# A change to a kernel

A Trainium2 kernel in raw Bass. Each change is traced through the code before it is run; then its result is given, and at the end why.

## The inputs

From the reference program:

~~~python
kernel_name = 'mk_adj_ffn_d1_adj_r2_a4f6fe'
~~~

The reference program's inputs, by name, type and shape:

~~~text
x: float32 [32, 256, 128]
adj: float32 [256, 256]
L0_gnn_W1: float32 [256, 128]
L0_gnn_b1: float32 [256]
L0_gnn_g1: float32 [256]
L0_gnn_be1: float32 [256]
L0_gnn_W2: float32 [128, 256]
L0_gnn_b2: float32 [128]
L0_gnn_g2: float32 [128]
L0_gnn_be2: float32 [128]
L0_ffn_Wg: float32 [128, 8]
L0_ffn_bg: float32 [8]
L0_ffn_W1: float32 [8, 128, 256]
L0_ffn_b1: float32 [8, 256]
L0_ffn_W2: float32 [8, 256, 128]
L0_ffn_b2: float32 [8, 128]
~~~

## The kernel

This version passes the check below. Parts that the changes do not touch are left out, as marked.

~~~python
from contextlib import ExitStack
import concourse.bass as bass
from concourse import mybir
F32 = mybir.dt.float32
F32R = mybir.dt.float32r
BF16 = mybir.dt.bfloat16
U32 = mybir.dt.uint32
ALU = mybir.AluOpType
ACT = mybir.ActivationFunctionType
AX_X = mybir.AxisListType.X
P = 128
EPS = 1e-5
def from_zero(value):
    return max(value, 0) if isinstance(value, int) else value
def held(engine, register, value):
    if isinstance(value, int):
        return value
    engine.reg_mov(register, value)
    return register
def gnn_moe_program(nc, x, adj, gw1, gb1, gg1, gbe1, gw2, gb2, gg2, gbe2, wg, bg, fw1, fb1, fw2, fb2, out):
    B, N, D = x.shape
    H = gw1.shape[0]
    E, _, FH = fw1.shape
    KT = N // P
    HT = H // P
    FT = FH // P
    BG = 2
    G = B // BG
    T = BG * N
    J = T // P
    PAIRS = G // 2
    LOADS = 8
# ... lines 33 to 35 left out
    with ExitStack() as ctx:
        def sb(name, shape, dt):
            return ctx.enter_context(nc.sbuf_tensor(name, shape, dt))
        def sem(name):
            return ctx.enter_context(nc.semaphore(name))
# ... lines 41 to 44 left out
        ident = sb("ident", [P, P], F32)
# ... lines 46 to 50 left out
        adj_sb = sb("adj_sb", [P, KT, N], F32)
# ... lines 52 to 58 left out
        NV = 3 * HT + 3 + E * FT + E
        vec_rows = sb("vec_rows", [P, P], F32)
        vec = sb("vec", [P, P], F32)
# ... lines 62 to 67 left out
        def column(name, k=0):
            return vec[:, names[name] + k:names[name] + k + 1]
        gw1_raw = sb("gw1_raw", [P, HT, D], F32)
        gw2_raw = sb("gw2_raw", [P, H], F32)
        gw_t = sb("gw_t", [P, 2 * HT, P], F32)
# ... lines 73 to 82 left out
        def w1(part, e, f):
            return part[:, e * FH + f * P:e * FH + (f + 1) * P]
        def w2(part, e, f):
            at = W1C + (e * FT + f) * D
            return part[:, at:at + D]
        phase_buf = sb("phase_buf", [P, 4 * T], F32)
        xln = phase_buf[:, 0:2 * T].rearrange("p (u j d) -> p u j d", u=2, j=J)
# ... lines 90 to 92 left out
        x_mv = sb("x_mv", [P, 2, J, 2], F32)
        x_var = sb("x_var", [P, 2, J], F32)
        x_rstd = sb("x_rstd", [P, 2, J], F32)
# ... lines 96 to 101 left out
        bn_scale = sb("bn_scale", [P, HT + 1], F32)
        bn_shift = sb("bn_shift", [P, HT + 1], F32)
        bn_mean_scaled = sb("bn_mean_scaled", [P, HT + 1], F32)
        at = 0
        def carve(count):
            nonlocal at
            at += count
            assert at <= G * T
            return spare[:, at - count:at]
        y_norm = carve(T)
        x_norm = carve(T).rearrange("p (j d) -> p j d", j=J)
# ... lines 113 to 126 left out
        mask_dram = nc.dram_tensor("mask_dram", (2, E * J, P), BF16).ap()
        psum = ctx.enter_context(nc.psum_tensor("psum", [P, 8, T], F32))
        agg_ps = psum[:, 0:2, :]
        h1_ps = psum[:, 2:6, :].rearrange("p (u k) t -> p u k t", u=2)
# ... lines 131 to 134 left out
        work_b = psum[:, 7, :]
# ... lines 136 to 138 left out
        vec_loaded = sem("vec_loaded")
        gw_loaded = sem("gw_loaded")
        fw_loaded = sem("fw_loaded")
        x_load = [sem(f"x_load{i}") for i in range(LOADS)]
        x_loaded = sem("x_loaded")
# ... lines 144 to 147 left out
        adj_scaled = sem("adj_scaled")
        adj_turned = sem("adj_turned")
        a_t_ready = sem("a_t_ready")
        weights_turned = sem("weights_turned")
        weights_ready = sem("weights_ready")
        wg_split = sem("wg_split")
        fw_split = sem("fw_split")
        ln_stats_step = sem("ln_stats_step")
        ln_mv_ready = sem("ln_mv_ready")
        ln_var_step = sem("ln_var_step")
        ln_rstd_ready = sem("ln_rstd_ready")
        xln_ready = sem("xln_ready")
        agg_done = sem("agg_done")
# ... lines 161 to 168 left out
        bn_ready = sem("bn_ready")
# ... lines 170 to 173 left out
        y_normed = sem("y_normed")
        y_turned = sem("y_turned")
        x2_ready = sem("x2_ready")
        x_normed = sem("x_normed")
        xt_done = sem("xt_done")
        xt_hi_ready = sem("xt_hi_ready")
        xt_lo_ready = sem("xt_lo_ready")
        gate_done = sem("gate_done")
        gate_step = sem("gate_step")
        mask_ready = sem("mask_ready")
        mask_turned = sem("mask_turned")
        mask_t_ready = sem("mask_t_ready")
# ... lines 186 to 195 left out
        out_ready = sem("out_ready")
        out_stored = [sem(f"out_stored{u}") for u in range(2)]
        block = ctx.enter_context(nc.Block())
        def group_tiles(g):
            return x_sb[:, bass.ds(g * J, J), :]
        def group_columns(buf, g):
            return buf[:, bass.ds(g * T, T)]
        @block.sync
        def _(sp):
            wait_count = ctx.enter_context(sp.register("wait_count"))
            sp.dma_start(adj_sb[:], adj.rearrange("(p k) m -> p k m", k=KT)).then_inc(adj_loaded, 16)
            per = B // LOADS
            def load_x(i):
                sp.dma_start(x_sb[:, i * per * KT:(i + 1) * per * KT, :].rearrange("p (b k) d -> p b (k d)", k=KT),
                             x_rows[:, i * per:(i + 1) * per, :]).then_inc(x_load[i], 16)
            load_x(0)
            sp.wait_ge(vec_zeroed, 1)
            for name, source in (("gb1", gb1), ("gg1", gg1), ("gbe1", gbe1), ("gb2", gb2), ("gg2", gg2), ("gbe2", gbe2)):
                rows = source.shape[0] // P
                sp.dma_start(vec_rows[names[name]:names[name] + rows, :],
                             source.rearrange("(k p) -> k p", p=P)).then_inc(vec_loaded, 16)
            sp.dma_start(vec_rows[names["fb1"]:names["fb1"] + E * FT, :],
                         fb1.rearrange("e (f p) -> (e f) p", p=P)).then_inc(vec_loaded, 16)
            sp.dma_start(vec_rows[names["fb2"]:names["fb2"] + E, :], fb2).then_inc(vec_loaded, 16)
            sp.dma_start(gw1_raw[:], gw1.rearrange("(k p) d -> p k d", p=P)).then_inc(gw_loaded, 16)
            sp.dma_start(gw2_raw[:], gw2).then_inc(gw_loaded, 16)
            for i in range(1, LOADS):
                load_x(i)
            sp.dma_start(wg_raw[:], wg).then_inc(fw_loaded, 16)
            sp.dma_start(bg_sb[:], bg.unsqueeze(0).to_broadcast([P, E])).then_inc(fw_loaded, 16)
            sp.dma_start(fw_raw[:, 0:W1C].rearrange("p (e h) -> p e h", e=E),
                         fw1.rearrange("e d h -> d e h")).then_inc(fw_loaded, 16)
            sp.dma_start(fw_raw[:, W1C:W1C + W2C].rearrange("p (e f d) -> p e f d", e=E, f=FT),
                         fw2.rearrange("e (f p) d -> p e f d", p=P)).then_inc(fw_loaded, 16)
            for i in range(LOADS):
                sp.wait_ge(x_load[i], 16)
                sp.sem_inc(x_loaded, G // LOADS)
            def spread_mask(g, i, u):
                sp.wait_ge(mask_t_ready, g + 1)
                sp.dma_start(mask_dram[u], mask_t[:]).then_inc(mask_stored, 16)
                settled = held(sp, wait_count, g * 16 + 16)
                sp.wait_ge(vec_zeroed, 1)
                sp.wait_ge(mask_stored, settled)
                sp.wait_ge(masked, from_zero((g - 1) * E))
                sp.dma_start(mask_bc[:, u].rearrange("p e t -> p (e t)"),
                             mask_dram[u].rearrange("r q -> (r q)").unsqueeze(0).to_broadcast([P, E * T])
                             ).then_inc(mask_loaded[u], 16)
            def store_out(g, u):
                settled = held(sp, wait_count, g + 1)
                sp.wait_ge(vec_zeroed, 1)
                sp.wait_ge(out_ready, settled)
                sp.dma_start(out_rows[:, bass.ds(g * BG, BG), :],
                             out_sb[:, u].rearrange("p (b k) d -> p b (k d)", k=KT)).then_inc(out_stored[u], 16)
            sp.wait_ge(fw_split, 4)
            spread_mask(0, 0, 0)
            def turn(i, first=False, last=False):
                for u in range(2):
                    g = i * 2 + u
                    if not (first and u == 0):
                        store_out(g - 1, 1 - u)
                    if not (last and u == 1):
                        spread_mask(g + 1, i, 1 - u)
# ... lines 258 to 265 left out
        def _(pool):
            wait_count = ctx.enter_context(pool.register("wait_count"))
            steps = 0
            def const(ins):
                nonlocal steps
                steps += 1
                ins.then_inc(const_ready, 1)
# ... lines 273 to 287 left out
            pool.wait_ge(const_ready, steps)
            pool.wait_ge(deg_ready, 1)
            pool.tensor_tensor(dinv[:], deg[:], minus_half[:, 0:KT], ALU.pow).then_inc(dinv_ready, 1)
            def layer_norm_rstd(n, u):
                settled = held(pool, wait_count, n + 1)
                pool.wait_ge(vec_zeroed, 1)
                pool.wait_ge(ln_mv_ready, settled)
                pool.tensor_scalar(x_var[:, u], x_mv[:, u, :, 1], EPS, None, ALU.add).then_inc(ln_var_step, 1)
                pool.wait_ge(ln_var_step, n + 1)
                pool.tensor_tensor(x_rstd[:, u], x_var[:, u], minus_half[:], ALU.pow).then_inc(ln_rstd_ready, 1)
            def batch_norm_rstd(at, mean_var, count, done):
                pool.wait_ge(bn_mv_ready, done)
                pool.tensor_scalar(bn_var[:, at:at + count], mean_var, EPS, None, ALU.add).then_inc(bn_var_step, 1)
                pool.wait_ge(bn_var_step, done)
                pool.tensor_tensor(bn_rstd[:, at:at + count], bn_var[:, at:at + count], minus_half[:, 0:count],
                                   ALU.pow).then_inc(bn_rstd_ready, 1)
            with pool.Fori(0, PAIRS) as i:
                for u in range(2):
                    layer_norm_rstd(i * 2 + u, u)
            batch_norm_rstd(0, h_mv[:, :, 1], HT, 1)
            pool.wait_ge(fw_loaded, 64)
            for a, b in ((0, W1C), (W1C, W1C + W2C)):
                pool.tensor_copy(fw_hi[:, a:b], fw_raw[:, a:b]).then_inc(fw_split, 1)
            pool.wait_ge(fw_split, 2)
            for a, b in ((0, W1C), (W1C, W1C + W2C)):
                pool.tensor_tensor(fw_lo[:, a:b], fw_raw[:, a:b], fw_hi[:, a:b].bitcast(F32),
                                   ALU.subtract).then_inc(fw_split, 1)
            batch_norm_rstd(HT, y_mv[:, 1:2], 1, 2)
            layer_norm_rstd(G, 0)
            def turn(i, last=False):
                for u in range(2):
                    g = i * 2 + u
                    for e in range(E):
                        if e == 2 and not (last and u == 1):
                            layer_norm_rstd(g + 1 + G, 1 - u)
                        if e >= 1:
                            pool.wait_ge(masked, g * E + e + 1)
                            pool.wait_ge(added, from_zero(g * (E - 1) + e - 1))
                            pool.tensor_tensor(ffn_sum[:, u], ffn_sum[:, u], y_masked[:, e % 2],
                                               ALU.add).then_inc(added, 1)
            turn(0)
            with pool.Fori(1, PAIRS - 1) as i:
# ... lines 330 to 332 left out
        def _(act):
            def evacuate_hidden(g, u):
                act.wait_ge(h1_done, g + 1)
                for k in range(HT):
                    act.activation(group_columns(h1[:, k, :], g), h1_ps[:, u, k, :], ACT.Identity,
                                   bias=column("gb1", k)).then_inc(h1_ready, 1)
            def evacuate_aggregate(g, u):
                act.wait_ge(agg_done, g + 1)
                act.copy(agg_t[:, u], agg_ps[:, u]).then_inc(agg_copied, 1)
            act.wait_ge(weights_ready, 2)
            evacuate_aggregate(0, 0)
            evacuate_aggregate(1, 1)
            evacuate_hidden(0, 0)
# ... lines 346 to 349 left out
            evacuate_hidden(G - 1, 1)
            act.wait_ge(bn_ready, 1)
            def relu(i):
                for u in range(2):
                    g = i * 2 + u
                    act.wait_ge(y_done, from_zero(g - 1))
                    for k in range(HT):
                        act.activation(h_relu[:, u, k, :], group_columns(h1[:, k, :], g), ACT.Relu,
                                       bias=bn_shift[:, k:k + 1], scale=bn_scale[:, k:k + 1]).then_inc(relu_done, 1)
            relu(0)
            with act.Fori(1, PAIRS) as i:
                relu(i)
            def split_hi_x(n, u):
                act.wait_ge(xt_done, n + 1)
                act.copy(xt_hi[:, u], work_b).then_inc(xt_hi_ready, 1)
            split_hi_x(0, 0)
            def turn(i, last=False):
                for u in range(2):
                    g = i * 2 + u
                    for e in range(E):
                        q = g * E + e
                        r = e % 2
                        for f in range(FT):
                            act.wait_ge(up_done, q * FT + f + 1)
                            if f == 0:
                                act.wait_ge(lo_done, from_zero(q - 1))
                            act.activation(hid[:, r, f, :], hid_ps[:, r, f, :], ACT.Gelu,
                                           bias=column("fb1", e * FT + f)).then_inc(gelu_done, 1)
                        act.wait_ge(gelu_done, (q + 1) * FT)
                        act.wait_ge(down_done, from_zero(q - 1))
                        act.copy(hid_hi[:, r], hid[:, r]).then_inc(hi_done, 1)
                        if e == 4 and not (last and u == 1):
                            split_hi_x(g + 1, 1 - u)
            turn(0)
            with act.Fori(1, PAIRS - 1) as i:
# ... lines 385 to 387 left out
        def _(dve):
            wait_count = ctx.enter_context(dve.register("wait_count"))
            dve.wait_ge(const_ready, 5)
            dve.wait_ge(adj_loaded, 16)
            dve.tensor_tensor(adj_sb[:], adj_sb[:], eye[:], ALU.add).then_inc(adj_step, 1)
            dve.wait_ge(adj_step, 1)
            dve.tensor_reduce(row_sum[:], adj_sb[:], AX_X, ALU.add).then_inc(adj_step, 1)
            dve.tensor_tensor(eye_adj[:], adj_sb[:], eye[:], ALU.mult).then_inc(adj_step, 1)
            dve.wait_ge(adj_step, 3)
            dve.tensor_reduce(diag[:], eye_adj[:], AX_X, ALU.add).then_inc(adj_step, 1)
            dve.wait_ge(col_sum_done, 1)
            dve.tensor_tensor(deg[:], work_a[:, 0:KT], row_sum[:], ALU.add).then_inc(adj_step, 1)
            dve.wait_ge(adj_step, 5)
            dve.tensor_tensor(deg[:], deg[:], diag[:], ALU.subtract).then_inc(deg_ready, 1)
            dve.wait_ge(weights_turned, 1)
            dve.tensor_copy(vec[:], h1_ps[:, 0, 0, 0:P]).then_inc(weights_ready, 1)
            dve.wait_ge(weights_turned, 2)
            dve.tensor_copy(gw_t[:], h1_ps[:, 0, 1, :].rearrange("p (c q) -> p c q", q=P)).then_inc(weights_ready, 1)
            def layer_norm_stats(g, n, u):
                tiles = group_tiles(g)
                for j in range(J):
                    ins = dve.bn_stats(x_stats[:, u, j, :], tiles[:, j, :])
                ins.then_inc(ln_stats_step, 1)
                settled = held(dve, wait_count, n + 1)
                dve.wait_ge(vec_zeroed, 1)
                dve.wait_ge(ln_stats_step, settled)
                for j in range(J):
                    ins = dve.bn_aggr(x_mv[:, u, j, :], x_stats[:, u, j, :])
                ins.then_inc(ln_mv_ready, 1)
            def layer_norm_apply(target, g, n, u, ready):
                dve.wait_ge(ln_rstd_ready, n + 1)
                tiles = group_tiles(g)
                for j in range(J):
                    ins = dve.tensor_scalar(target[:, j, :], tiles[:, j, :], x_mv[:, u, j, 0:1],
                                            x_rstd[:, u, j:j + 1], ALU.subtract, ALU.mult)
                ins.then_inc(ready, 1)
            def hidden_stats(g):
                settled = held(dve, wait_count, g * HT + HT)
                dve.wait_ge(vec_zeroed, 1)
                dve.wait_ge(h1_ready, settled)
                for k in range(HT):
                    ins = dve.bn_stats(h_stats[:, k, bass.ds(g, 1), :].rearrange("p a s -> p (a s)"),
                                       group_columns(h1[:, k, :], g))
                ins.then_inc(h1_counted, 1)
            dve.wait_ge(x_loaded, 1)
            layer_norm_stats(0, 0, 0)
            dve.wait_ge(dinv_ready, 1)
            for k in range(KT):
                dve.tensor_scalar(adj_sb[:, k, :], adj_sb[:, k, :], dinv[:, k:k + 1], None,
                                  ALU.mult).then_inc(adj_scaled, 1)
            dve.wait_ge(adj_turned, 1)
            for k in range(KT):
                dve.tensor_scalar(a_t[:, k, :], work_b[:, k * N:(k + 1) * N], dinv[:, k:k + 1], None,
                                  ALU.mult).then_inc(a_t_ready, 1)
            def gnn_turn(i, first=False, last=False):
                for u in range(2):
                    g = i * 2 + u
                    if not (last and u == 1):
                        settled = held(dve, wait_count, g + 2)
                        dve.wait_ge(vec_zeroed, 1)
                        dve.wait_ge(x_loaded, settled)
                        layer_norm_stats(g + 1, g + 1, 1 - u)
                    dve.wait_ge(agg_done, from_zero(g - 1))
                    layer_norm_apply(xln[:, u], g, g, u, xln_ready)
                    if not (first and u == 0):
                        hidden_stats(g - 1)
            gnn_turn(0, first=True)
            with dve.Fori(1, PAIRS - 1) as i:
                gnn_turn(i)
            gnn_turn(PAIRS - 1, last=True)
            hidden_stats(G - 1)
            def batch_norm(at, count, mean, gamma, beta, done):
                dve.wait_ge(bn_rstd_ready, done)
                c = slice(at, at + count)
                dve.tensor_tensor(bn_scale[:, c], bn_rstd[:, c], gamma, ALU.mult).then_inc(bn_step, 1)
                dve.wait_ge(bn_step, from_zero(2 * done - 1))
                dve.tensor_tensor(bn_mean_scaled[:, c], mean, bn_scale[:, c], ALU.mult).then_inc(bn_step, 1)
                dve.wait_ge(bn_step, 2 * done)
                dve.tensor_tensor(bn_shift[:, c], beta, bn_mean_scaled[:, c], ALU.subtract).then_inc(bn_ready, 1)
            dve.wait_ge(h1_counted, G)
            for k in range(HT):
# ... lines 469 to 476 left out
            with dve.Fori(0, PAIRS) as i:
                for u in range(2):
                    g = i * 2 + u
                    dve.wait_ge(y_done, g + 1)
                    dve.tensor_scalar(group_columns(y, g), y_ps[:, u], column("gb2"), None,
                                      ALU.add).then_inc(y_ready, 1)
                    settled = held(dve, wait_count, g + 1)
                    dve.wait_ge(vec_zeroed, 1)
                    dve.wait_ge(y_ready, settled)
                    dve.bn_stats(y_stats[:, bass.ds(g, 1), :].rearrange("p a s -> p (a s)"),
                                 group_columns(y, g)).then_inc(y_counted, 1)
            dve.wait_ge(y_counted, G)
            dve.bn_aggr(y_mv[:], y_stats[:].rearrange("p g s -> p (g s)")).then_inc(bn_mv_ready, 1)
            batch_norm(HT, 1, y_mv[:, 0:1], column("gg2"), column("gbe2"), 2)
            dve.wait_ge(bn_ready, 2)
            def norm_y(n):
                dve.wait_ge(y_turned, from_zero(n))
                dve.tensor_scalar(y_norm, group_columns(y, n), bn_scale[:, HT:HT + 1], bn_shift[:, HT:HT + 1],
                                  ALU.mult, ALU.add).then_inc(y_normed, 1)
            def add_residual(n, u):
                dve.wait_ge(y_turned, n + 1)
                tiles = group_tiles(n)
                dve.tensor_tensor(tiles, work_a.rearrange("p (j d) -> p j d", j=J), tiles, ALU.add).then_inc(x2_ready, 1)
                settled = held(dve, wait_count, n + 1)
                dve.wait_ge(vec_zeroed, 1)
                dve.wait_ge(x2_ready, settled)
                layer_norm_stats(n, n + G, u)
            def norm_x(n, u):
                dve.wait_ge(xt_done, from_zero(n))
                layer_norm_apply(x_norm, n, n + G, u, x_normed)
            def split_lo_x(n, u):
                dve.wait_ge(xt_hi_ready, n + 1)
                dve.tensor_tensor(xt_lo[:, u], work_b, xt_hi[:, u].bitcast(F32), ALU.subtract).then_inc(xt_lo_ready, 1)
            def pick_experts(n):
                dve.wait_ge(gate_done, n + 1)
                bias = bg_sb[:].unsqueeze(1).to_broadcast([P, J, E])
                dve.tensor_tensor(gate[:], work_a[:, 0:J * E].rearrange("p (j e) -> p j e", j=J), bias,
                                  ALU.add).then_inc(gate_step, 1)
                settled = held(dve, wait_count, n * 4 + 1)
                dve.wait_ge(vec_zeroed, 1)
                dve.wait_ge(gate_step, settled)
                for j in range(J):
                    ins = dve.max(gate_max[:, j, :], gate[:, j, :])
                ins.then_inc(gate_step, 1)
                settled = held(dve, wait_count, n * 4 + 2)
                dve.wait_ge(vec_zeroed, 1)
                dve.wait_ge(gate_step, settled)
                for j in range(J):
                    ins = dve.max_index(gate_idx[:, j, :], gate_max[:, j, :], gate[:, j, :])
                ins.then_inc(gate_step, 1)
                dve.wait_ge(gate_step, n * 4 + 3)
                for k in range(2):
                    ins = dve.tensor_tensor(picked[:, k], expert_number[:],
                                            gate_idx[:, :, k:k + 1].to_broadcast([P, J, E]), ALU.is_equal)
                ins.then_inc(gate_step, 1)
                dve.wait_ge(gate_step, n * 4 + 4)
                dve.wait_ge(mask_turned, from_zero(n))
                dve.tensor_tensor(mask[:].rearrange("p e j -> p j e"), picked[:, 0], picked[:, 1],
                                  ALU.add).then_inc(mask_ready, 1)
            def copy_mask(n):
                dve.wait_ge(mask_turned, n + 1)
                dve.wait_ge(mask_stored, from_zero(n * 16))
                dve.tensor_copy(mask_t[:], work_b[0:E * J, 0:P]).then_inc(mask_t_ready, 1)
            def mask_expert(g, e, i, u):
                q = g * E + e
                dve.wait_ge(down_done, q + 1)
                if e == 0:
                    dve.wait_ge(mask_loaded[u], i * 16 + 16)
                    dve.wait_ge(sum_turned, from_zero(g - 1))
                    target = ffn_sum[:, u]
                else:
                    dve.wait_ge(added, from_zero(g * (E - 1) + (e - 2 if e > 2 else 0)))
                    target = y_masked[:, e % 2]
                dve.scalar_tensor_tensor(out=target, in0=ffn_ps[:, e % 2], scalar=column("fb2", e),
                                         in1=mask_bc[:, u, e, :], op0=ALU.add, op1=ALU.mult).then_inc(masked, 1)
            def split_lo_hidden(g, e):
                q = g * E + e
                dve.wait_ge(hi_done, q + 1)
                dve.wait_ge(down_done, from_zero(q - 1))
                dve.tensor_tensor(hid_lo[:, e % 2], hid[:, e % 2], hid_hi[:, e % 2].bitcast(F32),
                                  ALU.subtract).then_inc(lo_done, 1)
            def finish(o, i, u):
                dve.wait_ge(sum_turned, o + 1)
                dve.wait_ge(out_stored[u], from_zero(i * 16))
                dve.tensor_tensor(out_sb[:, u], work_b.rearrange("p (j d) -> p j d", j=J), group_tiles(o),
                                  ALU.add).then_inc(out_ready, 1)
            norm_y(0)
            add_residual(0, 0)
            norm_x(0, 0)
            split_lo_x(0, 0)
            pick_experts(0)
            copy_mask(0)
            def turn(i, first=False, last=False):
                for u in range(2):
                    g = i * 2 + u
                    prepare = not (last and u == 1)
                    for e in range(E):
                        q = g * E + e
                        if e >= 2:
                            mask_expert(g, e - 2, i, u)
                        elif not (first and u == 0):
                            mask_expert(g - 1, E - 2 + e, i, 1 - u)
                        if prepare:
                            if e == 0:
                                norm_y(g + 1)
                            if e == 1:
                                add_residual(g + 1, 1 - u)
                            if e == 3:
                                norm_x(g + 1, 1 - u)
                            if e == 4:
                                split_lo_x(g + 1, 1 - u)
                            if e == 6:
                                pick_experts(g + 1)
                            if e == 7:
                                copy_mask(g + 1)
                        if e == 5 and not (first and u == 0):
                            finish(g - 1, i if u else i - 1, 1 - u)
                        split_lo_hidden(g, e)
            turn(0, first=True)
            with dve.Fori(1, PAIRS - 1) as i:
                turn(i)
# ... lines 598 to 602 left out
        def _(pe):
            def turn_tiles(target, source, count):
                for j in range(count):
                    ins = pe.transpose(target[:, j * P:(j + 1) * P], source(j), ident[:])
                return ins
# ... lines 608 to 611 left out
                    ins = pe.matmul(work_a[:, k:k + 1], adj_sb[:, l, k::KT], ones[:, 0:1],
                                    start=(l == 0), stop=(l == KT - 1))
            ins.then_inc(col_sum_done, 1)
            pe.wait_ge(vec_loaded, 8 * 16)
            pe.transpose(h1_ps[:, 0, 0, 0:P], vec_rows[:], ident[:]).then_inc(weights_turned, 1)
            pe.wait_ge(gw_loaded, 32)
            ins = turn_tiles(h1_ps[:, 0, 1, :],
                             lambda c: gw1_raw[:, c, :] if c < HT else gw2_raw[:, (c - HT) * P:(c - HT + 1) * P], 2 * HT)
            ins.then_inc(weights_turned, 1)
            pe.wait_ge(adj_scaled, KT)
            ins = turn_tiles(work_b, lambda c: adj_sb[:, c % KT, (c // KT)::KT], KT * KT)
            ins.then_inc(adj_turned, 1)
            pe.wait_ge(a_t_ready, KT)
            pe.wait_ge(weights_ready, 2)
            def aggregate(g, u):
                pe.wait_ge(xln_ready, g + 1)
                pe.wait_ge(agg_copied, from_zero(g - 1))
                for b in range(BG):
                    for k in range(KT):
                        ins = pe.matmul(agg_ps[:, u, b * N:(b + 1) * N], xln[:, u, b * KT + k, :], a_t[:, k, :],
                                        start=(k == 0), stop=(k == KT - 1))
                ins.then_inc(agg_done, 1)
            def hidden(g, u):
                pe.wait_ge(agg_copied, g + 1)
                pe.wait_ge(h1_ready, from_zero((g - 1) * HT))
                for k in range(HT):
                    ins = pe.matmul(h1_ps[:, u, k, :], gw_t[:, k, :], agg_t[:, u], start=True, stop=True)
                ins.then_inc(h1_done, 1)
# ... lines 640 to 651 left out
            def second_layer(i):
                for u in range(2):
                    g = i * 2 + u
                    pe.wait_ge(relu_done, g * HT + HT)
                    pe.wait_ge(y_ready, from_zero(g - 1))
                    for k in range(HT):
                        ins = pe.matmul(y_ps[:, u], gw_t[:, HT + k, :], h_relu[:, u, k, :],
                                        start=(k == 0), stop=(k == HT - 1))
                    ins.then_inc(y_done, 1)
            second_layer(0)
            with pe.Fori(1, PAIRS) as i:
                second_layer(i)
            def turn_y(n):
                pe.wait_ge(y_normed, n + 1)
                pe.wait_ge(gate_step, from_zero((n - 1) * 4 + 1))
                turn_tiles(work_a, lambda j: y_norm[:, j * P:(j + 1) * P], J).then_inc(y_turned, 1)
            def turn_x(n):
                pe.wait_ge(x_normed, n + 1)
                pe.wait_ge(mask_t_ready, from_zero(n))
                turn_tiles(work_b, lambda j: x_norm[:, j, :], J).then_inc(xt_done, 1)
            def gate_scores(n, u):
                pe.wait_ge(xt_lo_ready, n + 1)
                pe.wait_ge(x2_ready, n + 1)
                for j in range(J):
                    c = slice(j * P, (j + 1) * P)
                    o = work_a[:, j * E:(j + 1) * E]
                    pe.matmul(o, xt_hi[:, u, c], wg_hi[:], start=True, stop=False)
                    pe.matmul(o, xt_hi[:, u, c], wg_lo[:], start=False, stop=False)
                    ins = pe.matmul(o, xt_lo[:, u, c], wg_hi[:], start=False, stop=True)
                ins.then_inc(gate_done, 1)
            def turn_mask(n):
                pe.wait_ge(mask_ready, n + 1)
                pe.wait_ge(out_ready, from_zero(n - 1))
                pe.matmul(work_b[0:E * J, 0:P], mask[:].rearrange("p e j -> p (e j)"), ident_bf[:],
                          start=True, stop=True).then_inc(mask_turned, 1)
            def turn_sum(o, u, last=False):
                pe.wait_ge(added, (o + 1) * (E - 1))
                pe.wait_ge(xt_lo_ready, G if last else o + 2)
                turn_tiles(work_b, lambda j: ffn_sum[:, u, j * P:(j + 1) * P], J).then_inc(sum_turned, 1)
            def up(g, e, u):
                q = g * E + e
                if e == 0:
                    pe.wait_ge(xt_lo_ready, g + 1)
                pe.wait_ge(gelu_done, from_zero((q - 1) * FT))
                for f in range(FT):
                    o = hid_ps[:, e % 2, f, :]
                    pe.matmul(o, w1(fw_hi, e, f), xt_hi[:, u], start=True, stop=False)
                    pe.matmul(o, w1(fw_hi, e, f), xt_lo[:, u], start=False, stop=False)
                    pe.matmul(o, w1(fw_lo, e, f), xt_hi[:, u], start=False, stop=True).then_inc(up_done, 1)
            def down(g, e):
                q = g * E + e
                pe.wait_ge(lo_done, q + 1)
                pe.wait_ge(masked, from_zero(q - 1))
                o = ffn_ps[:, e % 2]
                for f in range(FT):
                    pe.matmul(o, w2(fw_hi, e, f), hid_hi[:, e % 2, f, :], start=(f == 0), stop=False)
                    pe.matmul(o, w2(fw_hi, e, f), hid_lo[:, e % 2, f, :], start=False, stop=False)
                    ins = pe.matmul(o, w2(fw_lo, e, f), hid_hi[:, e % 2, f, :], start=False, stop=(f == FT - 1))
                ins.then_inc(down_done, 1)
            turn_y(0)
            turn_x(0)
            pe.wait_ge(wg_split, 2)
            gate_scores(0, 0)
            turn_mask(0)
            pe.wait_ge(fw_split, 4)
            def turn(i, first=False, last=False):
                for u in range(2):
                    g = i * 2 + u
                    prepare = not (last and u == 1)
                    for e in range(E):
                        up(g, e, u)
                        if prepare:
                            if e == 1:
                                turn_y(g + 1)
                            if e == 4:
                                turn_x(g + 1)
                            if e == 5:
                                gate_scores(g + 1, 1 - u)
                        if e == 5 and not (first and u == 0):
                            turn_sum(g - 1, 1 - u)
                        if e == 7 and prepare:
                            turn_mask(g + 1)
                        if e >= 2:
                            down(g, e - 2)
                        elif not (first and u == 0):
                            down(g - 1, E - 2 + e)
# ... lines 738 to 740 left out
            turn(PAIRS - 1, last=True)
            for e in (E - 2, E - 1):
                down(G - 1, e)
            turn_sum(G - 1, 1, last=True)
_INS = ["x", "adj", "L0_gnn_W1", "L0_gnn_b1", "L0_gnn_g1", "L0_gnn_be1", "L0_gnn_W2", "L0_gnn_b2", "L0_gnn_g2",
        "L0_gnn_be2", "L0_ffn_Wg", "L0_ffn_bg", "L0_ffn_W1", "L0_ffn_b1", "L0_ffn_W2", "L0_ffn_b2"]
def kernel(**inputs):
    import numpy as _np
    import concourse.bacc as _bacc
    from concourse import mybir as _mybir
    from concourse.bass_utils import run_bass_kernel_spmd as _run
    nc = _bacc.Bacc("TRN2", target_bir_lowering=False, num_devices=1)
    arrays, args = {}, []
    for name in _INS:
        a = _np.ascontiguousarray(inputs[name])
        arrays[f"in_{name}_dram"] = a
        args.append(nc.dram_tensor(f"in_{name}_dram", a.shape, _mybir.dt.from_np(a.dtype), kind="ExternalInput").ap())
    shape = inputs["x"].shape
    out = nc.dram_tensor("out_0_dram", shape, _mybir.dt.float32, kind="ExternalOutput").ap()
    gnn_moe_program(nc, *args, out)
    r = _run(nc, [arrays], core_ids=[0])
    return r.results[0]["out_0_dram"]
~~~

## The check

Each version is built for the chip and then run in the instruction-level simulator with its race detector on. The run must end, and the outputs must be finite and agree with the reference within bounds. A version can fail by a data race, a semaphore race, a deadlock, NaN or inf, wrong values, a read of memory that it has not written, or a refusal by the build. The simulator fills memory that was never written with NaN and refuses most reads of bytes that still belong to an earlier tile. The race detector takes semaphore waits and drains, with what follows from them, as order. Queue order serves between TensorE's matmuls and transposes, except in the row-tile case below; on another engine it does not order a compute instruction's write after an earlier compute instruction's read, whatever the distance. It also counts as data races, when nothing orders them, two engines on one PSUM bank and 32-partition quadrant, reads included; two matmuls from different row tiles of one tiling mode into one bank and quadrant; and two Pool instructions in which different Q7 cores both read or both write the same 16 partitions, the cores being counted from each operand's start partition. A wait on an engine's compute instruction covers its earlier compute instructions. Most reads of SBUF or PSUM bytes last written under another tensor's name are refused, padding included.

## Change 1, to the kernel above

~~~diff
--- before.py
+++ after.py
@@ -154,6 +154,7 @@
         fw_split = sem("fw_split")
         ln_stats_step = sem("ln_stats_step")
         ln_mv_ready = sem("ln_mv_ready")
+        ln_centered = sem("ln_centered")
         ln_var_step = sem("ln_var_step")
         ln_rstd_ready = sem("ln_rstd_ready")
         xln_ready = sem("xln_ready")
@@ -209,6 +210,9 @@
                 sp.dma_start(x_sb[:, i * per * KT:(i + 1) * per * KT, :].rearrange("p (b k) d -> p b (k d)", k=KT),
                              x_rows[:, i * per:(i + 1) * per, :]).then_inc(x_load[i], 16)
             load_x(0)
+            sp.dma_start(gw1_raw[:], gw1.rearrange("(k p) d -> p k d", p=P)).then_inc(gw_loaded, 16)
+            sp.dma_start(gw2_raw[:], gw2).then_inc(gw_loaded, 16)
+            load_x(1)
             sp.wait_ge(vec_zeroed, 1)
             for name, source in (("gb1", gb1), ("gg1", gg1), ("gbe1", gbe1), ("gb2", gb2), ("gg2", gg2), ("gbe2", gbe2)):
                 rows = source.shape[0] // P
@@ -217,9 +221,7 @@
             sp.dma_start(vec_rows[names["fb1"]:names["fb1"] + E * FT, :],
                          fb1.rearrange("e (f p) -> (e f) p", p=P)).then_inc(vec_loaded, 16)
             sp.dma_start(vec_rows[names["fb2"]:names["fb2"] + E, :], fb2).then_inc(vec_loaded, 16)
-            sp.dma_start(gw1_raw[:], gw1.rearrange("(k p) d -> p k d", p=P)).then_inc(gw_loaded, 16)
-            sp.dma_start(gw2_raw[:], gw2).then_inc(gw_loaded, 16)
-            for i in range(1, LOADS):
+            for i in range(2, LOADS):
                 load_x(i)
             sp.dma_start(wg_raw[:], wg).then_inc(fw_loaded, 16)
             sp.dma_start(bg_sb[:], bg.unsqueeze(0).to_broadcast([P, E])).then_inc(fw_loaded, 16)
@@ -288,10 +290,12 @@
             pool.wait_ge(const_ready, steps)
             pool.wait_ge(deg_ready, 1)
             pool.tensor_tensor(dinv[:], deg[:], minus_half[:, 0:KT], ALU.pow).then_inc(dinv_ready, 1)
-            def layer_norm_rstd(n, u):
+            def center_tokens(target, g, n, u):
                 settled = held(pool, wait_count, n + 1)
                 pool.wait_ge(vec_zeroed, 1)
                 pool.wait_ge(ln_mv_ready, settled)
+                pool.tensor_tensor(target, group_tiles(g), x_mv[:, u, :, 0:1].to_broadcast([P, J, D]),
+                                   ALU.subtract).then_inc(ln_centered, 1)
                 pool.tensor_scalar(x_var[:, u], x_mv[:, u, :, 1], EPS, None, ALU.add).then_inc(ln_var_step, 1)
                 pool.wait_ge(ln_var_step, n + 1)
                 pool.tensor_tensor(x_rstd[:, u], x_var[:, u], minus_half[:], ALU.pow).then_inc(ln_rstd_ready, 1)
@@ -301,9 +305,14 @@
                 pool.wait_ge(bn_var_step, done)
                 pool.tensor_tensor(bn_rstd[:, at:at + count], bn_var[:, at:at + count], minus_half[:, 0:count],
                                    ALU.pow).then_inc(bn_rstd_ready, 1)
-            with pool.Fori(0, PAIRS) as i:
-                for u in range(2):
-                    layer_norm_rstd(i * 2 + u, u)
+            def center_turn(i):
+                for u in range(2):
+                    g = i * 2 + u
+                    pool.wait_ge(agg_done, from_zero(g - 1))
+                    center_tokens(xln[:, u], g, g, u)
+            center_turn(0)
+            with pool.Fori(1, PAIRS) as i:
+                center_turn(i)
             batch_norm_rstd(0, h_mv[:, :, 1], HT, 1)
             pool.wait_ge(fw_loaded, 64)
             for a, b in ((0, W1C), (W1C, W1C + W2C)):
@@ -313,13 +322,20 @@
                 pool.tensor_tensor(fw_lo[:, a:b], fw_raw[:, a:b], fw_hi[:, a:b].bitcast(F32),
                                    ALU.subtract).then_inc(fw_split, 1)
             batch_norm_rstd(HT, y_mv[:, 1:2], 1, 2)
-            layer_norm_rstd(G, 0)
+            def norm_x(n, u):
+                pool.wait_ge(xt_done, from_zero(n))
+                center_tokens(x_norm, n, n + G, u)
+                pool.wait_ge(ln_rstd_ready, n + G + 1)
+                pool.tensor_tensor(x_norm, x_norm, x_rstd[:, u].unsqueeze(2).to_broadcast([P, J, D]),
+                                   ALU.mult).then_inc(x_normed, 1)
+            norm_x(0, 0)
+            norm_x(1, 1)
             def turn(i, last=False):
                 for u in range(2):
                     g = i * 2 + u
                     for e in range(E):
-                        if e == 2 and not (last and u == 1):
-                            layer_norm_rstd(g + 1 + G, 1 - u)
+                        if e == 5 and not last:
+                            norm_x(g + 2, u)
                         if e >= 1:
                             pool.wait_ge(masked, g * E + e + 1)
                             pool.wait_ge(added, from_zero(g * (E - 1) + e - 1))
@@ -339,6 +355,10 @@
             def evacuate_aggregate(g, u):
                 act.wait_ge(agg_done, g + 1)
                 act.copy(agg_t[:, u], agg_ps[:, u]).then_inc(agg_copied, 1)
+            act.wait_ge(weights_turned, 1)
+            act.copy(gw_t[:], h1_ps[:, 0, 1, :].rearrange("p (c q) -> p c q", q=P)).then_inc(weights_ready, 1)
+            act.wait_ge(weights_turned, 2)
+            act.copy(vec[:], h1_ps[:, 0, 0, 0:P]).then_inc(weights_ready, 1)
             act.wait_ge(weights_ready, 2)
             evacuate_aggregate(0, 0)
             evacuate_aggregate(1, 1)
@@ -378,7 +398,7 @@
                         act.wait_ge(gelu_done, (q + 1) * FT)
                         act.wait_ge(down_done, from_zero(q - 1))
                         act.copy(hid_hi[:, r], hid[:, r]).then_inc(hi_done, 1)
-                        if e == 4 and not (last and u == 1):
+                        if e == 1 and not (last and u == 1):
                             split_hi_x(g + 1, 1 - u)
             turn(0)
             with act.Fori(1, PAIRS - 1) as i:
@@ -399,10 +419,6 @@
             dve.tensor_tensor(deg[:], work_a[:, 0:KT], row_sum[:], ALU.add).then_inc(adj_step, 1)
             dve.wait_ge(adj_step, 5)
             dve.tensor_tensor(deg[:], deg[:], diag[:], ALU.subtract).then_inc(deg_ready, 1)
-            dve.wait_ge(weights_turned, 1)
-            dve.tensor_copy(vec[:], h1_ps[:, 0, 0, 0:P]).then_inc(weights_ready, 1)
-            dve.wait_ge(weights_turned, 2)
-            dve.tensor_copy(gw_t[:], h1_ps[:, 0, 1, :].rearrange("p (c q) -> p c q", q=P)).then_inc(weights_ready, 1)
             def layer_norm_stats(g, n, u):
                 tiles = group_tiles(g)
                 for j in range(J):
@@ -414,13 +430,6 @@
                 for j in range(J):
                     ins = dve.bn_aggr(x_mv[:, u, j, :], x_stats[:, u, j, :])
                 ins.then_inc(ln_mv_ready, 1)
-            def layer_norm_apply(target, g, n, u, ready):
-                dve.wait_ge(ln_rstd_ready, n + 1)
-                tiles = group_tiles(g)
-                for j in range(J):
-                    ins = dve.tensor_scalar(target[:, j, :], tiles[:, j, :], x_mv[:, u, j, 0:1],
-                                            x_rstd[:, u, j:j + 1], ALU.subtract, ALU.mult)
-                ins.then_inc(ready, 1)
             def hidden_stats(g):
                 settled = held(dve, wait_count, g * HT + HT)
                 dve.wait_ge(vec_zeroed, 1)
@@ -429,12 +438,13 @@
                     ins = dve.bn_stats(h_stats[:, k, bass.ds(g, 1), :].rearrange("p a s -> p (a s)"),
                                        group_columns(h1[:, k, :], g))
                 ins.then_inc(h1_counted, 1)
-            dve.wait_ge(x_loaded, 1)
-            layer_norm_stats(0, 0, 0)
             dve.wait_ge(dinv_ready, 1)
             for k in range(KT):
                 dve.tensor_scalar(adj_sb[:, k, :], adj_sb[:, k, :], dinv[:, k:k + 1], None,
                                   ALU.mult).then_inc(adj_scaled, 1)
+            dve.wait_ge(x_loaded, 2)
+            layer_norm_stats(0, 0, 0)
+            layer_norm_stats(1, 1, 1)
             dve.wait_ge(adj_turned, 1)
             for k in range(KT):
                 dve.tensor_scalar(a_t[:, k, :], work_b[:, k * N:(k + 1) * N], dinv[:, k:k + 1], None,
@@ -442,19 +452,21 @@
             def gnn_turn(i, first=False, last=False):
                 for u in range(2):
                     g = i * 2 + u
-                    if not (last and u == 1):
-                        settled = held(dve, wait_count, g + 2)
+                    dve.wait_ge(ln_rstd_ready, g + 1)
+                    dve.tensor_tensor(xln[:, u], xln[:, u], x_rstd[:, u].unsqueeze(2).to_broadcast([P, J, D]),
+                                      ALU.mult).then_inc(xln_ready, 1)
+                    if not last:
+                        settled = held(dve, wait_count, g + 3)
                         dve.wait_ge(vec_zeroed, 1)
                         dve.wait_ge(x_loaded, settled)
-                        layer_norm_stats(g + 1, g + 1, 1 - u)
-                    dve.wait_ge(agg_done, from_zero(g - 1))
-                    layer_norm_apply(xln[:, u], g, g, u, xln_ready)
-                    if not (first and u == 0):
-                        hidden_stats(g - 1)
+                        layer_norm_stats(g + 2, g + 2, u)
+                    if not first:
+                        hidden_stats(g - 2)
             gnn_turn(0, first=True)
             with dve.Fori(1, PAIRS - 1) as i:
                 gnn_turn(i)
             gnn_turn(PAIRS - 1, last=True)
+            hidden_stats(G - 2)
             hidden_stats(G - 1)
             def batch_norm(at, count, mean, gamma, beta, done):
                 dve.wait_ge(bn_rstd_ready, done)
@@ -495,15 +507,13 @@
                                   ALU.mult, ALU.add).then_inc(y_normed, 1)
             def add_residual(n, u):
                 dve.wait_ge(y_turned, n + 1)
+                dve.wait_ge(ln_rstd_ready, n + G - 1)
                 tiles = group_tiles(n)
                 dve.tensor_tensor(tiles, work_a.rearrange("p (j d) -> p j d", j=J), tiles, ALU.add).then_inc(x2_ready, 1)
                 settled = held(dve, wait_count, n + 1)
                 dve.wait_ge(vec_zeroed, 1)
                 dve.wait_ge(x2_ready, settled)
                 layer_norm_stats(n, n + G, u)
-            def norm_x(n, u):
-                dve.wait_ge(xt_done, from_zero(n))
-                layer_norm_apply(x_norm, n, n + G, u, x_normed)
             def split_lo_x(n, u):
                 dve.wait_ge(xt_hi_ready, n + 1)
                 dve.tensor_tensor(xt_lo[:, u], work_b, xt_hi[:, u].bitcast(F32), ALU.subtract).then_inc(xt_lo_ready, 1)
@@ -561,11 +571,11 @@
                 dve.tensor_tensor(out_sb[:, u], work_b.rearrange("p (j d) -> p j d", j=J), group_tiles(o),
                                   ALU.add).then_inc(out_ready, 1)
             norm_y(0)
+            norm_y(1)
             add_residual(0, 0)
-            norm_x(0, 0)
+            add_residual(1, 1)
             split_lo_x(0, 0)
             pick_experts(0)
-            copy_mask(0)
             def turn(i, first=False, last=False):
                 for u in range(2):
                     g = i * 2 + u
@@ -576,21 +586,20 @@
                             mask_expert(g, e - 2, i, u)
                         elif not (first and u == 0):
                             mask_expert(g - 1, E - 2 + e, i, 1 - u)
-                        if prepare:
-                            if e == 0:
-                                norm_y(g + 1)
-                            if e == 1:
-                                add_residual(g + 1, 1 - u)
-                            if e == 3:
-                                norm_x(g + 1, 1 - u)
-                            if e == 4:
-                                split_lo_x(g + 1, 1 - u)
-                            if e == 6:
-                                pick_experts(g + 1)
-                            if e == 7:
-                                copy_mask(g + 1)
+                        if first and u == 0 and e == 1:
+                            copy_mask(0)
+                        if e == 2 and prepare:
+                            split_lo_x(g + 1, 1 - u)
+                        if e == 3 and not last:
+                            norm_y(g + 2)
+                        if e == 4 and prepare:
+                            pick_experts(g + 1)
                         if e == 5 and not (first and u == 0):
                             finish(g - 1, i if u else i - 1, 1 - u)
+                        if e == 6 and prepare:
+                            copy_mask(g + 1)
+                        if e == 6 and not last:
+                            add_residual(g + 2, u)
                         split_lo_hidden(g, e)
             turn(0, first=True)
             with dve.Fori(1, PAIRS - 1) as i:
@@ -612,15 +621,15 @@
                     ins = pe.matmul(work_a[:, k:k + 1], adj_sb[:, l, k::KT], ones[:, 0:1],
                                     start=(l == 0), stop=(l == KT - 1))
             ins.then_inc(col_sum_done, 1)
-            pe.wait_ge(vec_loaded, 8 * 16)
-            pe.transpose(h1_ps[:, 0, 0, 0:P], vec_rows[:], ident[:]).then_inc(weights_turned, 1)
+            pe.wait_ge(adj_scaled, KT)
+            ins = turn_tiles(work_b, lambda c: adj_sb[:, c % KT, (c // KT)::KT], KT * KT)
+            ins.then_inc(adj_turned, 1)
             pe.wait_ge(gw_loaded, 32)
             ins = turn_tiles(h1_ps[:, 0, 1, :],
                              lambda c: gw1_raw[:, c, :] if c < HT else gw2_raw[:, (c - HT) * P:(c - HT + 1) * P], 2 * HT)
             ins.then_inc(weights_turned, 1)
-            pe.wait_ge(adj_scaled, KT)
-            ins = turn_tiles(work_b, lambda c: adj_sb[:, c % KT, (c // KT)::KT], KT * KT)
-            ins.then_inc(adj_turned, 1)
+            pe.wait_ge(vec_loaded, 8 * 16)
+            pe.transpose(h1_ps[:, 0, 0, 0:P], vec_rows[:], ident[:]).then_inc(weights_turned, 1)
             pe.wait_ge(a_t_ready, KT)
             pe.wait_ge(weights_ready, 2)
             def aggregate(g, u):
@@ -663,7 +672,9 @@
                 second_layer(i)
             def turn_y(n):
                 pe.wait_ge(y_normed, n + 1)
-                pe.wait_ge(gate_step, from_zero((n - 1) * 4 + 1))
+                pe.wait_ge(x2_ready, from_zero(n))
+                if not (isinstance(n, int) and n < 2):
+                    pe.wait_ge(gate_step, (n - 2) * 4 + 5)
                 turn_tiles(work_a, lambda j: y_norm[:, j * P:(j + 1) * P], J).then_inc(y_turned, 1)
             def turn_x(n):
                 pe.wait_ge(x_normed, n + 1)
@@ -671,7 +682,7 @@
                 turn_tiles(work_b, lambda j: x_norm[:, j, :], J).then_inc(xt_done, 1)
             def gate_scores(n, u):
                 pe.wait_ge(xt_lo_ready, n + 1)
-                pe.wait_ge(x2_ready, n + 1)
+                pe.wait_ge(x2_ready, 2 if isinstance(n, int) and n == 0 else n + 1)
                 for j in range(J):
                     c = slice(j * P, (j + 1) * P)
                     o = work_a[:, j * E:(j + 1) * E]
@@ -684,9 +695,14 @@
                 pe.wait_ge(out_ready, from_zero(n - 1))
                 pe.matmul(work_b[0:E * J, 0:P], mask[:].rearrange("p e j -> p (e j)"), ident_bf[:],
                           start=True, stop=True).then_inc(mask_turned, 1)
-            def turn_sum(o, u, last=False):
+            def turn_sum(o, u):
                 pe.wait_ge(added, (o + 1) * (E - 1))
-                pe.wait_ge(xt_lo_ready, G if last else o + 2)
+                if isinstance(o, int) and o == G - 1:
+                    pe.wait_ge(out_ready, G - 1)
+                elif isinstance(o, int) and o == G - 2:
+                    pe.wait_ge(mask_t_ready, G)
+                else:
+                    pe.wait_ge(xt_lo_ready, o + 3)
                 turn_tiles(work_b, lambda j: ffn_sum[:, u, j * P:(j + 1) * P], J).then_inc(sum_turned, 1)
             def up(g, e, u):
                 q = g * E + e
@@ -709,10 +725,10 @@
                     ins = pe.matmul(o, w2(fw_lo, e, f), hid_hi[:, e % 2, f, :], start=False, stop=(f == FT - 1))
                 ins.then_inc(down_done, 1)
             turn_y(0)
+            turn_y(1)
             turn_x(0)
             pe.wait_ge(wg_split, 2)
             gate_scores(0, 0)
-            turn_mask(0)
             pe.wait_ge(fw_split, 4)
             def turn(i, first=False, last=False):
                 for u in range(2):
@@ -720,16 +736,17 @@
                     prepare = not (last and u == 1)
                     for e in range(E):
                         up(g, e, u)
-                        if prepare:
-                            if e == 1:
-                                turn_y(g + 1)
-                            if e == 4:
-                                turn_x(g + 1)
-                            if e == 5:
-                                gate_scores(g + 1, 1 - u)
-                        if e == 5 and not (first and u == 0):
+                        if first and u == 0 and e == 1:
+                            turn_mask(0)
+                        if e == 1 and prepare:
+                            turn_x(g + 1)
+                        if e == 3 and prepare:
+                            gate_scores(g + 1, 1 - u)
+                        if e == 4 and not (first and u == 0):
                             turn_sum(g - 1, 1 - u)
-                        if e == 7 and prepare:
+                        if e == 5 and not last:
+                            turn_y(g + 2)
+                        if e == 6 and prepare:
                             turn_mask(g + 1)
                         if e >= 2:
                             down(g, e - 2)
@@ -741,7 +758,7 @@
             turn(PAIRS - 1, last=True)
             for e in (E - 2, E - 1):
                 down(G - 1, e)
-            turn_sum(G - 1, 1, last=True)
+            turn_sum(G - 1, 1)
 _INS = ["x", "adj", "L0_gnn_W1", "L0_gnn_b1", "L0_gnn_g1", "L0_gnn_be1", "L0_gnn_W2", "L0_gnn_b2", "L0_gnn_g2",
         "L0_gnn_be2", "L0_ffn_Wg", "L0_ffn_bg", "L0_ffn_W1", "L0_ffn_b1", "L0_ffn_W2", "L0_ffn_b2"]
 def kernel(**inputs):
~~~

### Trace

1. Hunks in order.
 - New semaphore `ln_centered`.
 - SP: `gw1_raw`, `gw2_raw` and `load_x(1)` move ahead of the `vec_zeroed` wait.
 - Pool: `center_tokens` writes `xln` or `x_norm`, then `x_var`, `x_rstd`; new `center_turn` and `norm_x`.
 - ACT: evacuates `gw_t` and `vec` from `h1_ps`; `split_hi_x` moves from e=4 to e=1.
 - DVE: weight copies and `layer_norm_apply` go; statistics run two groups ahead; `hidden_stats` lags by two; the expert-loop helpers move.
 - PE: adjacency transposes first; new waits in `turn_y`, `gate_scores`, `turn_sum`; helpers move.

2. SP counts. `load_x` is called for 0, 1 and 2..7, once each. `vec_loaded` still gets 6+1+1 = 8 loads against `8 * 16`; `gw_loaded` gets 32. `gw1_raw` and `gw2_raw` are tensors of their own and are not among the zeroed rows.

3. Weights. PE writes `h1_ps[:, 0, 1, :]` (bank 3, `weights_turned` 1), then `h1_ps[:, 0, 0, 0:P]` (bank 2). Can ACT's read collide with the second transpose? The banks differ, and the PSUM page of the Trainium skill counts collisions per bank and quadrant. The next printed PE use of `h1_ps` follows `pe.wait_ge(weights_ready, 2)`. DVE no longer writes `vec`, yet reads its columns: first in `batch_norm`, after `hidden_stats` waited for `h1_ready`, an ACT increment later than the copies.

4. Start-up cycle? DVE scales `adj_sb` after `dinv_ready`; PE waits `adj_scaled`, transposes, raises `adj_turned`, then waits for weights. ACT needs only PE, and from PE DVE then needs only `adj_turned`. No cycle.

5. GNN slots. For g=2, u=0, Pool waits `agg_done` 1 (aggregate 0 finished reading `xln[:, 0]`) and `ln_mv_ready` 3. DVE multiplies after `ln_rstd_ready` g+1, a Pool instruction after the centring, so the unused `ln_centered` is not needed. Statistics g+2 overwrite `x_mv[:, u]` and `x_stats[:, u]` after that same wait, which covers the centring and the variance add. Pool's next `x_rstd[:, u]` write waits `ln_mv_ready` g+3, raised after the DVE multiply. `x_var[:, u]` is covered likewise: DVE's g+2 statistics follow the pow of g.

6. GNN trips. Before the loop: statistics 0 and 1, `x_loaded` 2. Trip i=0 does 2, 3 (`x_loaded` 3, 4). The last dynamic trip, i=PAIRS-2, reaches G-1; the final one does none. `hidden_stats` covers 0..G-3 inside and G-2, G-1 after: G increments, matching `h1_counted`. At group g it needs hidden g-2, less than the older demand of g-1. Lines 346-349 and 640-651 are left out, so the ACT and PE order there is not traced.

7. Residual phase slots. `add_residual(n)` waits `ln_rstd_ready` n+G-1, the pow of index n+G-2, the previous user of slot u: n=0 needs G-1, n=1 needs G. In Pool `norm_x`, the multiply reads `x_rstd[:, u]` and a later Pool write replaces it; queue order would not serve. `norm_x(n+2)` first waits `xt_done` n+2, raised by `turn_x(n+1)` after `x_normed` n+2, which covers multiply n. The in-place multiply waits `ln_rstd_ready` n+G+1, so the centring has landed. `x_norm` is rewritten only after `xt_done` n.

8. `work_a` (turned y, gate scores). Prologue: `turn_y(0)`; `add_residual(0)` gives `x2_ready` 1; `turn_y(1)` waits for it; `gate_scores(0)` waits `x2_ready` 2. Does `gate_scores(1)` overwrite scores of group 0 still being read? It waits `xt_lo_ready` 2, from `split_lo_x(1)`, later on DVE than `pick_experts(0)`. `turn_y(2)` waits `gate_step` 5, the first step of pick 1. Middle: `turn_y(g+2)` waits 4g+5, the first step of pick g+1; `gate_scores(g+2)` waits `x2_ready` g+3. Every handover has its wait.

9. `work_b`. At group g: e=1 `turn_x(g+1)` after `mask_t_ready` g+1; e=4 `turn_sum(g-1)` after `xt_lo_ready` g+2, which follows the ACT read; e=6 `turn_mask(g+1)` after `out_ready` g; `copy_mask(g+1)` releases the next `turn_x`. For g=0 no sum is turned, and `turn_mask(1)` waits `mask_ready` 2, raised after `split_lo_x(1)`. At g=G-1, `turn_sum(G-2)` waits `mask_t_ready` G; the final one waits `out_ready` G-1.

10. `y_norm`: `norm_y(n)` waits `y_turned` n, so the transpose of n-1 has read it. `picked`: pick g+1 follows `copy_mask(g)`, which waited for `mask_turned` g+1 and so for the last mask add.

11. Moved `split_hi_x` at e=1. It rewrites `xt_hi[:, 1-u]`, read by `up(g-1, 7)`. The wait `xt_done` g+2 is on `turn_x(g+1)`, issued after those matmuls, and covers them. `xt_lo` follows through `xt_hi_ready`.

12. Deadlock, g=0. PE e=1: `turn_mask(0)`, then `turn_x(1)` needs `mask_t_ready` 1; DVE gives it at e=1, after `split_lo_hidden(0, 0)`, which needs only up 0. ACT then splits x 1; DVE e=2 gets `down(0, 0)` and splits low; PE e=3 scores gate 1; DVE e=4 picks; PE e=5 turns y 2.

13. Pool could block at e=5: `norm_x(2)` needs `ln_mv_ready` G+3, from `add_residual(2)` at DVE e=6. Before it DVE does `mask_expert(0, 4)`, wanting `added` 2; Pool's adds 1..4 precede the block, and add 4 needs `masked` 5, that same mask. Then `mask_expert(0, 5)` and `(0, 6)` want `added` 3 and 4, available. `(0, 7)` wants 5, after `norm_x(2)` completes with `xt_done` 2 already raised. So the circle does not shut.

14. Middle g: `turn_x(g+1)` needs `norm_x(g+1)`, done by Pool in group g-1 after DVE's e=6 there. `turn_sum(g-1)` needs `added` 7g, whose masks are at DVE g e=0, 1 and downs at PE e=0, 1. `finish(g-1)` at DVE e=5 follows PE e=4. Last: y, residual and `norm_x` stop at G-1 from i=PAIRS-2; x, gate and mask stop at u=0 of the last pair. SP's `spread_mask(g+1)` still follows the store released at e=5 and the mask copied at e=6. Lines 598-602 are left out; their tail is not judged.

15. Operands. Pool's new operations are SBUF only, all starting at partition 0; broadcasts match [P, J, D]. Subtract then multiply in fp32 equals the removed two-operation form. ACT reads PSUM and writes fp32 SBUF.

16. Weighing. No fault was found in the printed lines. The riskiest new access is Pool's rewrite of `x_norm` and `x_rstd` two groups on, closed by `pool.wait_ge(xt_done, from_zero(n))`; next is `work_a`, closed by `pe.wait_ge(gate_step, (n - 2) * 4 + 5)`. The version is forecast to pass.

Verdict before the run: it passes the check (chance of passing: 86 in 100).

### Result

The version passed the check.

## Why change 1 passed

A near version deadlocked:

~~~text
DeadlockException: Deadlock detected!
simulate(): machine quiescent with 30 timeline(s) still parked — deadlock:
  core 0 I-100: parked on SemWait { wait: SyncWait { sync_type: semaphore, id: 157, ant_name: Some("mask_t_ready"), wait_mode: sem_ge_imm, wait_value: Some(2), wait_reg: None }, receive_overhead_ns: 0 }
  core 0 I-1672: parked on SemWait { wait: SyncWait { sync_type: semaphore, id: 165, ant_name: Some("down_done"), wait_mode: sem_ge_imm, wait_value: Some(2), wait_reg: None }, receive_overhead_ns: 11 }
[cut]
~~~

From that version to this one (the hunks that bear on the fault; 7 others are left out):

~~~diff
--- before.py
+++ after.py
@@ -684,5 +683,5 @@
             def gate_scores(n, u):
                 pe.wait_ge(xt_lo_ready, n + 1)
-                pe.wait_ge(x2_ready, min(n + 2, G) if isinstance(n, int) else n + 2)
+                pe.wait_ge(x2_ready, 2 if isinstance(n, int) and n == 0 else n + 1)
                 for j in range(J):
                     c = slice(j * P, (j + 1) * P)
~~~

The tightest place is PE's chain through `work_a`. In group 0, PE issues `gate_scores(1)` at e=3, before `turn_y(2)` and, within e=3, before `down(0, 1)`.

The passing line `pe.wait_ge(x2_ready, 2 if isinstance(n, int) and n == 0 else n + 1)` asks 2 there, and the prologue's `add_residual(0, 0)` and `add_residual(1, 1)` already give it. For n = 0 it also asks 2, so `turn_y(1)`'s tiles are read before scores overwrite them.

The near version asked n + 2, which is 3 for n = 1. The third increment comes from `add_residual(2)`, which waits `y_turned` 3, from `turn_y(2)`. That stands later on the same PE queue, and itself waits `gate_step` 5, which needs `gate_scores(1)`. PE therefore waited on its own later work.

The message fits: one instruction is parked on `down_done` 2, the increment of `down(0, 1)`, and SP's likely `spread_mask(1)` on `mask_t_ready` 2. The cut list does not name PE's wait, so the cycle is read from the code. The rule also comes from the code: an in-order queue cannot pass a wait that only its later instructions satisfy.

A one-line revert alone was not run.

On a chip. No chip run of this version is shown, and a pass in the simulator leaves that open.

The trace in hindsight. The forecast was right. Step 12 decided it: its group 0 walk puts `gate_scores(1)` at PE e=3 before `turn_y(2)` at e=5. Step 8 gives the working count, `x2_ready` g+3 for `gate_scores(g+2)`, but no step tests that wait for a circle, and step 16 ranks `x_norm` as riskiest.



Steps 6 and 14 leave the GNN loops of ACT and PE and the DVE tail to left-out lines. Step 2's claim about the zeroed rows also rests on unprinted code. The pass settles steps 12 to 14's doubt over deadlock in the simulator.

To carry over. When a software pipeline is deepened and a helper's wait is raised by one turn, check that the increment it now asks for is not produced through an instruction later on the same engine's queue.
